# A change to a kernel

A Trainium2 kernel in raw Bass. Each change is traced through the code before it is run; then its result is given, and at the end why.

## The inputs

From the reference program:

~~~python
kernel_name = 'mk_lm_tower_d1_tok_ids512_r4_56e98f'
~~~

The reference program's inputs, by name, type and shape:

~~~text
x: int32 [128, 128]
L0_tok_conv_w: float32 [128, 8000, 3]
L0_attn_ln_g: float32 [128]
L0_attn_ln_b: float32 [128]
L0_attn_Wh: float32 [128, 512]
L0_attn_bh: float32 [512]
L0_attn_Wqk: float32 [128, 128]
L0_attn_bqk: float32 [128]
L0_attn_gamma: float32 [2, 128]
L0_attn_beta: float32 [2, 128]
L0_attn_Wo: float32 [256, 128]
L0_attn_bo: float32 [128]
L0_ffn_ln1_g: float32 [128]
L0_ffn_ln1_b: float32 [128]
L0_ffn_wq: float32 [128, 128]
L0_ffn_wk: float32 [128, 128]
L0_ffn_wv: float32 [128, 128]
L0_ffn_wo: float32 [128, 128]
L0_ffn_ln2_g: float32 [128]
L0_ffn_ln2_b: float32 [128]
L0_ffn_wr: float32 [128, 64]
L0_ffn_w1: float32 [64, 128, 512]
L0_ffn_b1: float32 [64, 512]
L0_ffn_w2: float32 [64, 512, 128]
L0_ffn_b2: float32 [64, 128]
~~~

## The kernel

This version passes the check below. Parts that the changes do not touch are left out, as marked.

~~~python
from contextlib import ExitStack
import numpy as np
import concourse.bass as bass
from concourse import mybir
F32 = mybir.dt.float32
BF16 = mybir.dt.bfloat16
I32 = mybir.dt.int32
U32 = mybir.dt.uint32
ALU = mybir.AluOpType
ACT = mybir.ActivationFunctionType
AX = mybir.AxisListType.X
P = 128
VOCAB = 8000
TAPS = 3
SEQS = 128
G = 4
GROUPS = SEQS // G
N = G * P
HEADS = 8
DH = P // HEADS
E = 64
FF = 512
FC = FF // P
TOKENS = SEQS * P
CAP = 2 * (TOKENS * 2 // E)
SLOTS = E * CAP
ROW = 132
EPS = 1e-5
BACK_PART = 2048
BACK_PARTS = TOKENS * 2 // BACK_PART
NOWHERE = 1 << 24
(C_LNG, C_LNB, C_BQK, C_GA0, C_GA1, C_BE0, C_BE1, C_BG0, C_BG1,
 C_L1G, C_L1B, C_L2G, C_L2B) = range(13)
NVEC = 13
def after(eng, sem, value):
    if not isinstance(value, int) or value > 0:
        eng.wait_ge(sem, value)
def pipelined(eng, body, lag, pairs_from=2):
    for i in range(2 * pairs_from):
        body(i, i // 2, i % 2, lambda l, i=i: 0 <= i - l)
    with eng.Fori(pairs_from, GROUPS // 2) as pair:
        for parity in range(2):
            body(pair * 2 + parity, pair, parity, lambda l: True)
    for i in range(GROUPS, GROUPS + lag):
        body(i, i // 2, i % 2, lambda l, i=i: i - l < GROUPS)
def settle(eng, s):
    eng.sem_inc(s.settled, 1)
class Shared:
    pass
def constants(nc, ctx, s, ins):
    def sb(name, shape, dt=F32):
        return ctx.enter_context(nc.sbuf_tensor(name, shape, dt))
    s.vec = sb("vec", [P, NVEC])
    s.ident = sb("ident", [P, P])
    s.h = sb("h_all", [P, SEQS, P])
    s.gates = sb("gates", [P, SEQS, 2])
    s.counts = sb("counts", [1, E], I32)
    s.expo = sb("expo", [P, 2 * G])
    const_ready = s.const_ready = ctx.enter_context(nc.semaphore("const_ready"))
    s.settled = ctx.enter_context(nc.semaphore("settled"))
    vec_loaded = ctx.enter_context(nc.semaphore("vec_loaded"))
    with nc.Block() as block:
        @block.sync
        def _(sp):
            sp.dma_start(s.vec[:], ins["vecs"]).then_inc(vec_loaded, 16)
            sp.wait_ge(vec_loaded, 16)
        @block.gpsimd
        def _(pool):
            nc.gpsimd.memset(s.ident[:], 1.0).then_inc(const_ready, 1)
            nc.gpsimd.memset(s.expo[:], -0.5).then_inc(const_ready, 1)
            pool.wait_ge(const_ready, 2)
            nc.gpsimd.affine_select(out=s.ident[:], in_=s.ident[:], compare_op=ALU.is_equal, fill=0.0,
                                    base=0, pattern=[[-1, P]], channel_multiplier=1).then_inc(const_ready, 1)
            pool.wait_ge(const_ready, 3)
def phase1(nc, s, ins):
    with ExitStack() as ctx:
        def sb(name, shape, dt=F32):
            return ctx.enter_context(nc.sbuf_tensor("a_" + name, shape, dt))
        def sem(name):
            return ctx.enter_context(nc.semaphore("a_" + name))
# ... lines 81 to 109 left out
        bank = [ctx.enter_context(nc.psum_tensor(f"a_bank{i}", [P, 512], F32)) for i in range(8)]
# ... lines 111 to 121 left out
        LOADS = 6
        PAIR0 = 3
        with nc.Block() as block:
            @block.sync
            def _(sp):
# ... lines 127 to 131 left out
                sp.wait_ge(zero_made, 2)
                with sp.Fori(0, GROUPS) as i:
                    sp.wait_ge(conv_done, i + 1)
                    for part in range(E // GROUPS):
# ... lines 136 to 139 left out
            def _(pool):
# ... lines 141 to 179 left out
                pipelined(pool, body, 1)
            @block.tensor
            def _(pe):
                pe.wait_ge(loaded, 16 * LOADS)
                pe.wait_ge(shift_made, 4)
                def body(i, pair, par, on):
# ... lines 186 to 188 left out
                    if on(2):
                        pe.wait_ge(n_done, g + 1)
                        after(pe, nt_done, g)
                        for t in range(G):
                            last = nc.tensor.transpose(b_n[:, t * P:(t + 1) * P], n[b][:, t, :], s.ident[:])
                        last.then_inc(nt_ps, 1)
                    if on(4):
# ... lines 196 to 198 left out
                        for ch, bk in enumerate((b_vt0, b_vt1)):
                            for t in range(G):
                                sl = slice(t * P, (t + 1) * P)
                                last = nc.tensor.matmul(bk[:, sl], v[d][:, t, ch * P:(ch + 1) * P], at[:, sl],
                                                        start=True, stop=True)
                            last.then_inc(vt_ps, 1)
                    if on(2):
                        pe.wait_ge(nt_done, g + 1)
                        after(pe, vb_done, 2 * g)
                        nc.tensor.matmul(b_x[:], wqk[:], nt[b][:], start=True, stop=True).then_inc(z_ps, 1)
                        nc.tensor.matmul(b_y[:], wh[:, 2 * P:3 * P], nt[b][:], start=True, stop=True).then_inc(g_ps, 1)
                    if on(3):
                        pe.wait_ge(qk_done, 2 * w + 2)
                        after(pe, r_done, w)
                        for t in range(G):
                            sl = slice(t * P, (t + 1) * P)
                            last = nc.tensor.matmul(b_s[:, sl], k[c][:, sl], q[c][:, sl], start=True, stop=True)
                        last.then_inc(sim_ps, 1)
                    if on(2):
                        pe.wait_ge(z_done, g + 1)
                        nc.tensor.matmul(b_x[:], wh[:, 3 * P:4 * P], nt[b][:], start=True, stop=True).then_inc(g_ps, 1)
                    if on(4):
                        pe.wait_ge(vg_done, 2 * x + 2)
                        after(pe, h1_done, x)
                        for t in range(G):
                            for ch in range(2):
                                last = nc.tensor.matmul(b_o[:, t * P:(t + 1) * P], vg[:, ch, t * P:(t + 1) * P],
                                                        wo[:, ch, :], start=(ch == 0), stop=(ch == 1))
                        last.then_inc(o_ps, 1)
                    if on(2):
                        for half, bk in enumerate((b_y, b_x)):
                            pe.wait_ge(g_done, 2 * g + 1 + half)
                            for j in range(2):
                                t = 2 * half + j
                                last = nc.tensor.matmul(bk[:, j * 256:(j + 1) * 256], nt[b][:, t * P:(t + 1) * P],
                                                        wh[:, 0:2 * P], start=True, stop=True)
                            last.then_inc(v_ps, 1)
                    if on(0):
                        pe.wait_ge(emb_in[par], pair * 16 * G + 16 * G)
                        after(pe, h0_done, i)
                        nc.tensor.matmul(b_conv[:], down[:], emb[par][:, :, 0:P], start=True, stop=False)
                        nc.tensor.matmul(b_conv[:], up[:], emb[par][:, :, 2 * P:3 * P], start=False,
                                         stop=True).then_inc(conv_done, 1)
                pipelined(pe, body, 4, PAIR0)
            @block.scalar
            def _(act):
# ... lines 245 to 266 left out
                pipelined(act, body, 3, PAIR0)
            @block.vector
            def _(dve):
                nc.vector.memset(zrow[:], 0.0).then_inc(zero_made, 1)
                dve.wait_ge(zero_made, 1)
                nc.vector.memset(zrow[:, :, P:P + 1].bitcast(I32), NOWHERE).then_inc(zero_made, 1)
                dve.wait_ge(loaded, 16 * LOADS)
                def body(i, pair, par, on):
# ... lines 275 to 277 left out
                    if on(2):
                        dve.wait_ge(nt_ps, g + 1)
                        after(dve, v_ps, 2 * (g - 1))
                        nc.vector.tensor_scalar(nt[b][:], b_n[:], s.vec[:, C_LNG:C_LNG + 1], s.vec[:, C_LNB:C_LNB + 1],
                                                ALU.mult, ALU.add).then_inc(nt_done, 1)
                    if on(4):
                        after(dve, o_ps, x)
                        for ch, bk in enumerate((b_vt0, b_vt1)):
                            dve.wait_ge(vt_ps, 2 * x + 1 + ch)
                            nc.vector.tensor_tensor(vg[:, ch, :], bk[:], gate[y][:, ch, :], ALU.mult).then_inc(vg_done, 1)
                    if on(2):
                        dve.wait_ge(z_done, g + 1)
                        after(dve, sim_ps, g - 1)
                        for dst, ga, be in ((q, C_GA0, C_BE0), (k, C_GA1, C_BE1)):
                            nc.vector.tensor_scalar(dst[b][:], z[b][:], s.vec[:, ga:ga + 1], s.vec[:, be:be + 1],
                                                    ALU.mult, ALU.add).then_inc(qk_done, 1)
                    if on(3):
                        dve.wait_ge(sim_ps, w + 1)
                        after(dve, at_done, w)
                        nc.vector.tensor_scalar(r[:], b_s[:], 0.0, 1.0 / P, ALU.max, ALU.mult).then_inc(r_done, 1)
                    if on(1):
                        m, d = i - 1, 1 - par
                        dve.wait_ge(rs_done, m + 1)
                        after(dve, nt_ps, m - 1)
                        for t in range(G):
                            last = nc.vector.tensor_scalar(n[d][:, t, :], h0[d][:, t, :], mv[d][:, t, 0:1],
                                                           rs[d][:, 1, t:t + 1], ALU.subtract, ALU.mult)
                        last.then_inc(n_done, 1)
                        after(dve, hu_done, m)
                        for t in range(G):
                            last = nc.vector.tensor_scalar(u[:, t, :], h0[d][:, t, :], mv[d][:, t, 0:1],
                                                           rs[d][:, 0, t:t + 1], ALU.subtract, ALU.mult)
                        last.then_inc(u_done, 1)
                        nc.vector.tensor_tensor(hb[:], h0[d][:], bo[:].rearrange("p (t n) -> p t n", t=1).to_broadcast([P, G, P]),
                                                ALU.add).then_inc(hb_done, 1)
                    if on(4):
                        dve.wait_ge(o_ps, x + 1)
                        dve.wait_ge(hu_done, x + 1)
                        hs = s.h[:, bass.ds(x * G, G), :]
                        nc.vector.tensor_tensor(hs, b_o[:].rearrange("p (t n) -> p t n", t=G), hs,
                                                ALU.add).then_inc(h1_done, 1)
                    if on(2):
                        for half, bk in enumerate((b_y, b_x)):
                            dve.wait_ge(v_ps, 2 * g + 1 + half)
                            after(dve, v_done, 2 * (g - 1) + 1 + half)
                            nc.vector.tensor_tensor(
                                vpre[:, 2 * half:2 * half + 2, :], bk[:].rearrange("p (j n) -> p j n", j=2),
                                bv[:].rearrange("p (j n) -> p j n", j=1).to_broadcast([P, 2, 2 * P]),
                                ALU.add).then_inc(vb_done, 1)
                    if on(0):
                        dve.wait_ge(conv_done, i + 1)
                        after(dve, n_done, i - 1)
                        after(dve, hb_done, i - 1)
                        nc.vector.tensor_tensor(h0[par][:], b_conv[:].rearrange("p (t n) -> p t n", t=G),
                                                emb[par][:, :, P:2 * P], ALU.add).then_inc(h0_done, 1)
                        dve.wait_ge(h0_done, i + 1)
                        after(dve, mv_done, G * i)
                        settle(dve, s)
                        for t in range(G):
                            nc.vector.bn_stats(bn[:, t, :], h0[par][:, t, :]).then_inc(bn_done, 1)
                        for t in range(G):
                            dve.wait_ge(bn_done, G * i + t + 1)
                            settle(dve, s)
                            nc.vector.bn_aggr(mv[par][:, t, :], bn[:, t, :]).then_inc(mv_done, 1)
                pipelined(dve, body, 4, PAIR0)
def phase2(nc, s, ins):
    with ExitStack() as ctx:
        def sb(name, shape, dt=F32):
            return ctx.enter_context(nc.sbuf_tensor("b_" + name, shape, dt))
        def two(name, shape, dt=F32):
            return [sb(f"{name}{i}", shape, dt) for i in range(2)]
        def sem(name):
            return ctx.enter_context(nc.semaphore("b_" + name))
# ... lines 351 to 359 left out
        before = sb("before", [P, P], BF16)
# ... lines 361 to 367 left out
        n = two("n", [P, G, P])
        xt = sb("xt", [P, N])
        q = two("q", [P, N])
        k = sb("k", [P, N])
# ... lines 372 to 405 left out
        p_o = ctx.enter_context(nc.psum_tensor("b_o", [P, 512], F32))
        p_r = ctx.enter_context(nc.psum_tensor("b_r", [P, 512], F32))
        b_x = ctx.enter_context(nc.psum_tensor("b_x", [P, 512], F32))
        b_y = ctx.enter_context(nc.psum_tensor("b_y", [P, 512], F32))
        p_s = ctx.enter_context(nc.psum_tensor("b_s", [P, 1024], F32))
        p_t = ctx.enter_context(nc.psum_tensor("b_t", [P, 1024], F32))
        loaded, made, filled = sem("loaded"), sem("made"), sem("filled")
        bn_done, mv_done, ve_done, rs_done, n_done = sem("bn"), sem("mv"), sem("ve"), sem("rs"), sem("n")
        copy_done, nn_done, sum_done = sem("copy"), sem("nn"), sem("sum")
        nt_ps, xt_done, q_ps, q_done, k_ps, k_done = (sem(x) for x in ("nt_ps", "xt", "q_ps", "q", "k_ps", "k"))
        kma_done, kmb_done, v_ps, v_done = sem("kma"), sem("kmb"), sem("v_ps"), sem("v")
        s_ps, mx_done, ex_done, et_ps, eta_done, etb_done, pv_ps = (
# ... lines 418 to 427 left out
        LOADS = 5
        PAIR0 = 4
        HALF = HEADS // 2
        KEYS_ACT = 3
        STEPS = 12
        with nc.Block() as block:
            @block.sync
            def _(sp):
                for dst, src in ((wq, "wq"), (wk, "wk"), (wv, "wv"), (wo, "wo"), (wr, "wr")):
                    sp.dma_start(dst[:], ins[src]).then_inc(loaded, 16)
                sp.wait_ge(loaded, 16 * LOADS)
                sp.wait_ge(zeros_made, 1)
                with sp.Fori(0, BACK_PARTS) as part:
                    sp.wait_ge(wo_ps, (part + 1) * (GROUPS // BACK_PARTS))
                    sp.dma_start(ins["back_parts"][bass.ds(part * P, P)], zeros[:]).then_inc(zeroed, 16)
                sp.wait_ge(zeroed, 16 * BACK_PARTS)
            @block.gpsimd
            def _(pool):
                made_n = [0]
                def make(ins_):
                    ins_.then_inc(made, 1)
                    made_n[0] += 1
# ... lines 450 to 533 left out
                for b in range(2):
                    pool.wait_ge(scattered[b], 16 * 2 * G * (GROUPS // 2))
            @block.tensor
            def _(pe):
                pe.wait_ge(loaded, 16 * LOADS)
                pe.wait_ge(made, s.made2)
                def body(i, pair, par, on):
# ... lines 541 to 543 left out
                    def scores(w, c, t, half):
                        pe.wait_ge(kma_done, 2 * w + half + 1)
                        pe.wait_ge(kmb_done, 2 * w + half + 1)
                        after(pe, ex_done, 2 * (G * w + t) + half - 1)
                        nc.tensor.matmul(p_s[:, half * 512:(half + 1) * 512], q[c][:, t * P:(t + 1) * P],
                                         km[c][:, HALF * half:HALF * half + HALF, t * P:(t + 1) * P],
                                         start=True, stop=True).then_inc(s_ps, 1)
                    def turn(t, half):
                        pe.wait_ge(ex_done, 2 * (G * w + t) + half + 1)
                        after(pe, etb_done if half else eta_done, G * w + t)
                        for hd in range(HALF * half, HALF * half + HALF):
                            last = nc.tensor.transpose(p_t[:, hd * P:(hd + 1) * P], ex[t % 2][:, hd, :], s.ident[:])
                        last.then_inc(et_ps, 1)
                    def weigh(t):
                        pe.wait_ge(eta_done, G * w + t + 1)
                        pe.wait_ge(etb_done, G * w + t + 1)
                        if t == 0:
                            pe.wait_ge(v_done, 2 * w + 2)
                            after(pe, att_done, w)
                        for gr in range(4):
                            for hp in range(2):
                                last = nc.tensor.matmul(p_o[32 * gr:32 * gr + 32, t * P:(t + 1) * P],
                                                        vpad[c][:, t * 4 + gr, hp, :], et[t % 2][:, 2 * gr + hp, :],
                                                        start=(hp == 0), stop=(hp == 1))
                        last.then_inc(pv_ps, 1)
# ... lines 569 to 571 left out
                    if on(2):
                        pe.wait_ge(n_done, g + 1)
                        after(pe, lg_done, r)
                        for t in range(G):
                            last = nc.tensor.transpose(b_y[:, t * P:(t + 1) * P], n[b][:, t, :], s.ident[:])
                        last.then_inc(nt_ps, 1)
                    if on(3):
                        scores(w, c, 1, 1)
                        turn(0, 1)
                    if on(4):
                        pe.wait_ge(att_done, f + 1)
                        pe.wait_ge(rden_done, f + 1)
                        for t in range(G):
                            last = nc.tensor.matmul(p_r[:, t * P:(t + 1) * P], att[:, t * P:(t + 1) * P], wo[:],
                                                    start=True, stop=True)
                        last.then_inc(wo_ps, 1)
                    if on(2):
                        pe.wait_ge(xt_done, g + 1)
                        nc.tensor.matmul(b_y[:], wq[:], xt[:], start=True, stop=True).then_inc(q_ps, 1)
                    if on(3):
                        scores(w, c, 2, 0)
                        turn(1, 0)
                        weigh(0)
                    if on(2):
                        after(pe, v_done, 2 * g)
                        after(pe, x2_done, r)
                        nc.tensor.matmul(b_x[:], wk[:], xt[:], start=True, stop=True).then_inc(k_ps, 1)
                    if on(3):
                        scores(w, c, 2, 1)
# ... lines 601 to 607 left out
                    if on(2):
                        pe.wait_ge(k_done, g + 1)
                        for t in range(G):
                            last = nc.tensor.matmul(b_x[:, t * P:(t + 1) * P], xt[:, t * P:(t + 1) * P], wv[:],
                                                    start=True, stop=True)
                        last.then_inc(v_ps, 1)
                    if on(6):
# ... lines 615 to 617 left out
                        after(pe, cb_done, 2 * o)
                        nc.tensor.matmul(p_r[:, 0:G * E], before[:], ohs[:], start=True, stop=False, skip_group_check=True)
                        for t in range(G):
                            last = nc.tensor.matmul(
                                p_r[:, (t + 1) * E:(G + 1) * E].rearrange("p (t e) -> p t e", e=E), ones[:],
                                ohs[:, t:t + 1, :].to_broadcast([P, G - t, E]), start=False, stop=(t == G - 1),
# ... lines 624 to 631 left out
                    if on(5):
# ... lines 633 to 636 left out
                        for t in range(G):
                            last = nc.tensor.transpose(b_x[:, t * P:(t + 1) * P], rows[1 - par][:, t, 0, 0:P], s.ident[:])
                        last.then_inc(x2_ps, 1)
                    if on(2):
                        scores(g, b, 0, 1)
                    if on(3):
# ... lines 643 to 647 left out
                        for t in range(G):
                            last = nc.tensor.transpose(p_r[:, t * P:(t + 1) * P], rwide[:, t * P:(t + 1) * P], s.ident[:])
                        last.then_inc(r_ps, 1)
                        weigh(3)
                    if on(5):
# ... lines 653 to 656 left out
                        for t in range(G):
                            last = nc.tensor.matmul(b_y[:, t * E:(t + 1) * E], x2t[:, t * P:(t + 1) * P], wr[:],
                                                    start=True, stop=True)
                        last.then_inc(lg_ps, 1)
                pipelined(pe, body, 6, PAIR0)
            @block.scalar
            def _(act):
                act.wait_ge(made, s.made2)
                def body(i, pair, par, on):
# ... lines 666 to 668 left out
                    def exps(w, c, t, half):
                        act.wait_ge(mx_done, 2 * (G * w + t) + half + 1)
                        after(act, et_ps, 2 * (G * w + t) + half - 3)
                        if t == 0:
                            after(act, rsum_done, w - 1)
                        for hd in range(HALF * half, HALF * half + HALF):
                            last = nc.scalar.activation(ex[t % 2][:, hd, :], p_s[:, hd * P:(hd + 1) * P], ACT.Exp,
                                                        bias=mx[t % 2][:, hd:hd + 1],
                                                        accum_out=sums[c][:, t * HEADS + hd:t * HEADS + hd + 1])
                        last.then_inc(ex_done, 1)
                    def one_head_keys(half):
                        for hd in range(HALF * half, HALF * half + KEYS_ACT):
                            last = nc.scalar.activation(km[b][:, hd, :], k[:], ACT.Copy, scale=headmask[:, hd:hd + 1])
                        last.then_inc(kma_done, 1)
                    def eta(t):
                        act.wait_ge(et_ps, 2 * (G * w + t) + 1)
                        after(act, pv_ps, G * w + t - 1)
                        nc.scalar.copy(et[t % 2][:, 0:4, :], p_t[:, 0:512].rearrange("p (h n) -> p h n", h=4)).then_inc(eta_done, 1)
                    if on(2):
                        act.wait_ge(nt_ps, g + 1)
                        after(act, v_ps, g)
                        nc.scalar.activation(xt[:], b_y[:], ACT.Identity, bias=s.vec[:, C_L1B:C_L1B + 1],
                                             scale=s.vec[:, C_L1G:C_L1G + 1]).then_inc(xt_done, 1)
                    if on(3):
# ... lines 693 to 741 left out
                pipelined(act, body, 6, PAIR0)
            @block.vector
            def _(dve):
                V = nc.vector
                V.memset(zeros[:], 0.0).then_inc(zeros_made, 1)
                dve.wait_ge(made, s.made2)
                def stats(src, bnb, mvb, bn_sem, mv_sem, k0):
                    after(dve, mv_sem, G * k0)
                    settle(dve, s)
                    for t in range(G):
                        V.bn_stats(bnb[:, t, :], src(t)).then_inc(bn_sem, 1)
                    for t in range(G):
                        dve.wait_ge(bn_sem, G * k0 + t + 1)
                        settle(dve, s)
                        V.bn_aggr(mvb[:, t, :], bnb[:, t, :]).then_inc(mv_sem, 1)
                def body(i, pair, par, on):
# ... lines 758 to 760 left out
                    def maxes(w, t, half):
                        dve.wait_ge(s_ps, 2 * (G * w + t) + half + 1)
                        after(dve, ex_done, 2 * (G * w + t) + half - 3)
                        V.tensor_reduce(mx[t % 2][:, HALF * half:HALF * half + HALF],
                                        p_s[:, half * 512:(half + 1) * 512].rearrange("p (h n) -> p h n", h=HALF), AX,
                                        ALU.max, negate=True).then_inc(mx_done, 1)
                    def one_head_keys(half):
                        for hd in range(HALF * half + KEYS_ACT, HALF * half + HALF):
                            last = V.tensor_scalar(km[b][:, hd, :], k[:], headmask[:, hd:hd + 1], None, ALU.mult)
                        last.then_inc(kmb_done, 1)
                    def etb(t):
                        dve.wait_ge(et_ps, 2 * (G * w + t) + 2)
                        after(dve, pv_ps, G * w + t - 1)
                        V.tensor_copy(et[t % 2][:, 4:8, :], p_t[:, 512:1024].rearrange("p (h n) -> p h n", h=4)).then_inc(etb_done, 1)
                    count = [0]
                    def stepped(ins_):
                        count[0] += 1
                        ins_.then_inc(step, 1)
                    def steps_done(group=o):
                        dve.wait_ge(step, STEPS * group + count[0])
                    if on(3):
                        maxes(w, 1, 0)
# ... lines 783 to 790 left out
                    if on(7):
                        z, count[0] = i - 7, STEPS - 4
                        dve.wait_ge(el_done, z + 1)
                        stepped(V.tensor_scalar(gs[:], el[:], 1.0, None, ALU.add))
# ... lines 795 to 799 left out
                        stepped(V.tensor_tensor(s.gates[:, bass.ds(z * G, G), :], gg[:],
                                                keep[:].rearrange("p (t k) -> p t k", k=2), ALU.mult))
                        count[0] = 0
                    if on(6):
                        dve.wait_ge(lg_done, o + 1)
# ... lines 805 to 857 left out
                    if on(2):
                        dve.wait_ge(v_ps, g + 1)
                        after(dve, pv_ps, G * (g - 1))
                        for hp in range(2):
                            V.tensor_copy(vpad[b][:, :, hp, 16 * hp:16 * hp + 16],
                                          b_x[:].rearrange("p (a k d) -> p a k d", k=2, d=DH)[:, :, hp, :]).then_inc(v_done, 1)
                    if on(1):
                        m, d = i - 1, 1 - par
                        dve.wait_ge(rs_done, 2 * m + 2)
                        after(dve, nt_ps, m - 1)
                        for t in range(G):
                            last = V.tensor_scalar(n[d][:, t, :], s.h[:, bass.ds(m * G + t, 1), :].rearrange("p a n -> p (a n)"),
                                                   mv[d][:, t, 0:1], rs[d][:, 1, t:t + 1], ALU.subtract, ALU.mult)
                        last.then_inc(n_done, 1)
                    if on(2):
                        maxes(g, 0, 0)
                    if on(6):
                        dve.wait_ge(cum_ps, o + 1)
                        V.tensor_tensor(cb[:], p_r[:, 0:G * E].rearrange("p (t e) -> p t e", e=E),
                                        base[:].rearrange("p (a e) -> p a e", a=1).to_broadcast([P, G, E]),
                                        ALU.add).then_inc(cb_done, 1)
                        dve.wait_ge(cb_done, 2 * o + 1)
                        V.tensor_tensor(base[:], p_r[:, G * E:(G + 1) * E], base[:], ALU.add).then_inc(cb_done, 1)
                        dve.wait_ge(cb_done, 2 * o + 2)
                    if on(3):
                        dve.wait_ge(ex_done, 2 * G * (w + 1))
                        V.reciprocal(rsum[:], sums[c][:]).then_inc(rsum_done, 1)
                        dve.wait_ge(rsum_done, w + 1)
                        after(dve, r_ps, w)
                        V.tensor_copy(rwide[:].rearrange("p (a d) -> p a d", d=DH),
                                      rsum[:].rearrange("p (a d) -> p a d", d=1).to_broadcast([P, G * HEADS, DH])
                                      ).then_inc(rwide_done, 1)
                    if on(2):
                        maxes(g, 0, 1)
                    if on(3):
                        etb(3)
                    if on(6):
                        stepped(V.tensor_tensor(
                            pm[:].rearrange("p (t k) e -> p t k e", k=2), oh[:].rearrange("p (t k) e -> p t k e", k=2),
                            cb[:].rearrange("p t (a e) -> p t a e", a=1).to_broadcast([P, G, 2, E]), ALU.mult))
                        steps_done()
                        stepped(V.tensor_reduce(pos[:], pm[:], AX, ALU.add))
                        steps_done()
                        stepped(V.tensor_scalar(keep[:], pos[:], float(CAP), None, ALU.is_lt))
                        stepped(V.scalar_tensor_tensor(slot[:], ixf[:].rearrange("p t k -> p (t k)"), float(CAP), pos[:],
                                                       ALU.mult, ALU.add))
                        steps_done()
                        stepped(V.tensor_scalar(far[:], keep[:], -float(NOWHERE), float(NOWHERE), ALU.mult, ALU.add))
                        steps_done()
                        V.tensor_tensor(sidx[par][:], slot[:], far[:], ALU.add).then_inc(slot_done, 1)
                    if on(3):
                        dve.wait_ge(pv_ps, G * w + G)
                        dve.wait_ge(rden_done, w + 1)
                        after(dve, wo_ps, w)
                        V.tensor_tensor(att[:], p_o[:], rden[:], ALU.mult).then_inc(att_done, 1)
                pipelined(dve, body, 7, PAIR0)
                dve.wait_ge(cb_done, 2 * GROUPS)
                V.tensor_copy(s.counts[:], base[0:1, :]).then_inc(counted, 1)
                dve.wait_ge(counted, 1)
def phase3(nc, s, ins):
    UNIT = ((0, 1), (1, 1), (2, 2), (4, 4))
    NU = len(UNIT)
    BUFS = 4
    assert sum(n for _, n in UNIT) * P == CAP
    with ExitStack() as ctx:
        def sb(name, shape, dt=F32):
            return ctx.enter_context(nc.sbuf_tensor("c_" + name, shape, dt))
        def sem(name):
            return ctx.enter_context(nc.semaphore("c_" + name))
        b1 = sb("b1", [P, E * FC])
        w12 = [sb(f"w12_{i}", [P, 2 * FF + P]) for i in range(BUFS)]
        xin = [sb(f"xin{i}", [P, CAP // P, ROW]) for i in range(BUFS)]
        dest = [sb(f"dest{i}", [P, CAP // P], I32) for i in range(BUFS)]
        xt = [sb(f"xt{i}", [P, CAP]) for i in range(2)]
        ht = [sb(f"ht{i}", [P, FC, CAP]) for i in range(2)]
        y = [sb(f"y{i}", [P, CAP // P, P]) for i in range(2)]
        p_x, p_y = ([ctx.enter_context(nc.psum_tensor(f"c_{x}{i}", [P, 512], F32)) for i in range(2)] for x in ("px", "py"))
        p_h = [ctx.enter_context(nc.psum_tensor(f"c_ph{i}", [P, 512], F32)) for i in range(FC)]
        b_loaded = sem("b_loaded")
        w_loaded = [sem(f"w_loaded{i}") for i in range(BUFS)]
        x_loaded = [[sem(f"x_loaded{i}_{u}") for u in range(NU)] for i in range(BUFS)]
        sent = [sem(f"sent{u}") for u in range(NU)]
        buffers_sent = sem("buffers_sent")
        x_ps, xt_done, dest_done, h_ps, ht_done, y_ps, y_done = (
            sem(x) for x in ("x_ps", "xt", "dest", "h_ps", "ht", "y_ps", "y"))
        def experts(body, eng, lag):
            regs = [eng.alloc_register(f"rows{r}") for r in range(4)]
            def step(i, quad, ph, on):
                if on(0):
                    eng.load(regs[ph], s.counts[0:1, bass.ds(i, 1)])
                body(i, quad, ph, on, lambda l: regs[(ph - l) % 4])
            for i in range(4):
                step(i, i // 4, i % 4, lambda l, i=i: 0 <= i - l)
            with eng.Fori(1, E // 4) as quad:
                for ph in range(4):
                    step(quad * 4 + ph, quad, ph, lambda l: True)
            for i in range(E, E + lag):
                step(i, i // 4, i % 4, lambda l, i=i: i - l < E)
        def later_units(eng, count, work, skipped):
            with eng.If_cmp(count, UNIT[1][0] * P, "IS_GT"):
                work(1)
                with eng.If_cmp(count, UNIT[2][0] * P, "IS_GT"):
                    work(2)
                    with eng.If_cmp(count, UNIT[3][0] * P, "IS_GT"):
                        work(3)
                    with eng.Else():
                        skipped(3)
                with eng.Else():
                    skipped(2)
            with eng.Else():
                skipped(1)
        def counting(eng, done, e, steps=1):
            def skipped(u):
                eng.wait_ge(done, (e * NU + u) * steps)
                eng.sem_inc(done, (NU - u) * steps)
            return skipped
        with nc.Block() as block:
            @block.sync
            def _(sp):
                sp.dma_start(b1[:], ins["b1"]).then_inc(b_loaded, 16)
                def body(e, quad, ph, on, count):
                    after(sp, x_ps, NU * (e - BUFS) + NU)
                    after(sp, dest_done, NU * (e - BUFS) + NU)
                    def load(u):
                        first, n = UNIT[u]
                        sp.dma_start(xin[ph][:, first:first + n, :],
                                     ins["slots"][bass.ds(e * CAP + first * P, n * P)].rearrange("(p t) n -> p t n", t=n)
                                     ).then_inc(x_loaded[ph][u], 16)
                    def skipped(u):
                        for v in range(u, NU):
                            sp.sem_inc(x_loaded[ph][v], 16)
                    load(0)
                    after(sp, y_done, NU * (e - BUFS) + NU)
                    sp.dma_start(w12[ph][:],
                                 ins["w12"][bass.ds(e, 1)].rearrange("a p f -> p (a f)")).then_inc(w_loaded[ph], 16)
                    later_units(sp, count(0), load, skipped)
                experts(body, sp, 0)
            @block.tensor
            def _(pe):
                def body(i, quad, ph, on, count):
                    def turn(u):
                        e, b = i, ph
                        first, n = UNIT[u]
                        pe.wait_ge(x_loaded[b][u], 16 * quad + 16)
                        after(pe, xt_done, NU * e + u - 1)
                        for t in range(n):
                            last = nc.tensor.transpose(p_x[u % 2][:, t * P:(t + 1) * P], xin[b][:, first + t, 0:P], s.ident[:])
                        last.then_inc(x_ps, 1)
                    def layer1(u):
                        e, b = i - 1, (ph - 1) % 4
                        first, n = UNIT[u]
                        cols = slice(first * P, (first + n) * P)
                        pe.wait_ge(xt_done, NU * e + u + 1)
                        if u == 0:
                            pe.wait_ge(w_loaded[b], 16 * (quad + (ph - 1) // 4) + 16)
                            after(pe, ht_done, FC * NU * e)
                        for ch in range(FC):
                            if u > 0:
                                pe.wait_ge(ht_done, FC * (NU * e + u - 1) + ch + 1)
                            nc.tensor.matmul(p_h[ch][:, 0:n * P], w12[b][:, 0:FF].rearrange("p (f c) -> p c f", c=FC)[:, ch, :],
                                             xt[b % 2][:, cols], start=True, stop=True).then_inc(h_ps, 1)
                    def layer2(u):
                        e, b = i - 2, (ph - 2) % 4
                        first, n = UNIT[u]
                        pe.wait_ge(ht_done, FC * (NU * e + u) + FC)
                        after(pe, y_done, NU * e + u - 1)
                        for t in range(n):
                            for ch in range(FC):
                                last = nc.tensor.matmul(p_y[u % 2][:, t * P:(t + 1) * P],
                                                        ht[b % 2][:, ch, (first + t) * P:(first + t + 1) * P],
                                                        w12[b][:, FF + ch * P:FF + (ch + 1) * P], start=(ch == 0), stop=(ch == FC - 1))
                        last.then_inc(y_ps, 1)
                    if on(1):
                        layer1(0)
                    if on(2):
                        layer2(0)
                    if on(0):
                        turn(0)
                    if on(1):
                        later_units(pe, count(1), layer1, counting(pe, h_ps, i - 1, FC))
                    if on(2):
                        later_units(pe, count(2), layer2, counting(pe, y_ps, i - 2))
                    if on(0):
                        later_units(pe, count(0), turn, counting(pe, x_ps, i))
                experts(body, pe, 2)
            @block.scalar
            def _(act):
                act.wait_ge(b_loaded, 16)
                def body(i, quad, ph, on, count):
                    def gelu(u):
                        e, b = i - 1, (ph - 1) % 2
                        first, n = UNIT[u]
                        if u == 0:
                            after(act, y_ps, NU * (e - 2) + NU)
                        for ch in range(FC):
                            act.wait_ge(h_ps, FC * (NU * e + u) + ch + 1)
                            settle(act, s)
                            nc.scalar.activation(ht[b][:, ch, first * P:(first + n) * P], p_h[ch][:, 0:n * P],
                                                 ACT.Gelu_apprx_tanh, bias=b1[:, bass.ds(e * FC + ch, 1)]).then_inc(ht_done, 1)
                    if on(1):
                        gelu(0)
                        later_units(act, count(1), gelu, counting(act, ht_done, i - 1, FC))
                experts(body, act, 1)
            @block.vector
            def _(dve):
                def body(i, quad, ph, on, count):
                    def affine(u):
                        e, b = i, ph % 2
                        first, n = UNIT[u]
                        if u == 0:
                            after(dve, h_ps, FC * (NU * (e - 2) + NU))
                        dve.wait_ge(x_ps, NU * e + u + 1)
                        nc.vector.tensor_scalar(xt[b][:, first * P:(first + n) * P], p_x[u % 2][:, 0:n * P],
                                                s.vec[:, C_L2G:C_L2G + 1], s.vec[:, C_L2B:C_L2B + 1],
                                                ALU.mult, ALU.add).then_inc(xt_done, 1)
                    def result(u):
                        e, b = i - 2, (ph - 2) % 4
                        first, n = UNIT[u]
                        dve.wait_ge(y_ps, NU * e + u + 1)
                        if u == 0:
                            after(dve, buffers_sent, e - 1)
                        nc.vector.tensor_tensor(y[b % 2][:, first:first + n, :],
                                                p_y[u % 2][:, 0:n * P].rearrange("p (t n) -> p t n", t=n),
                                                w12[b][:, 2 * FF:].rearrange("p (t n) -> p t n", t=1).to_broadcast([P, n, P]),
                                                ALU.add).then_inc(y_done, 1)
                    if on(0):
                        affine(0)
                    if on(2):
                        result(0)
                    if on(2):
                        later_units(dve, count(2), result, counting(dve, y_done, i - 2))
                    if on(0):
                        later_units(dve, count(0), affine, counting(dve, xt_done, i))
                experts(body, dve, 2)
            @block.gpsimd
            def _(pool):
                issued = [pool.alloc_register(f"issued{u}") for u in range(NU)]
                for reg in issued:
                    pool.reg_mov(reg, 0)
                def body(i, quad, ph, on, count):
                    def keep_dest(u):
                        e, b = i, ph
                        first, n = UNIT[u]
                        pool.wait_ge(x_loaded[b][u], 16 * quad + 16)
                        settle(pool, s)
                        nc.gpsimd.tensor_copy(dest[b][:, first:first + n],
                                              xin[b][:, first:first + n, P:P + 1].bitcast(I32).rearrange("p t a -> p (t a)")
                                              ).then_inc(dest_done, 1)
                    def send(u):
                        e, b = i - 2, (ph - 2) % 4
                        first, n = UNIT[u]
                        pool.wait_ge(y_done, NU * e + u + 1)
                        pool.wait_ge(dest_done, NU * e + u + 1)
                        settle(pool, s)
                        for t in range(first, first + n):
                            nc.gpsimd.indirect_dma_start(
                                ins["back"], bass.IndirectOffsetOnAxis(ap=dest[b][:, t:t + 1], axis=0),
                                y[b % 2][:, t, :], None, bounds_check=2 * TOKENS - 1, oob_is_err=False).then_inc(sent[u], 16)
                        pool.reg_add(issued[u], issued[u], 16 * n)
                    def landed(u):
                        pool.wait_ge(sent[u], issued[u])
                        settle(pool, s)
                    if on(3):
                        landed(0)
                        later_units(pool, count(3), landed, lambda u: None)
                        pool.sem_inc(buffers_sent, 1)
                    if on(0):
                        keep_dest(0)
                        later_units(pool, count(0), keep_dest, counting(pool, dest_done, i))
                    if on(2):
                        send(0)
                        later_units(pool, count(2), send, lambda u: None)
                experts(body, pool, 3)
def phase4(nc, s, ins, out):
    BUFS = 4
    with ExitStack() as ctx:
        def sb(name, shape, dt=F32):
            return ctx.enter_context(nc.sbuf_tensor("d_" + name, shape, dt))
        def sem(name):
            return ctx.enter_context(nc.semaphore("d_" + name))
        got = [sb(f"got{i}", [P, G, 2, P]) for i in range(BUFS)]
        second = [sb(f"second{i}", [P, G, P]) for i in range(2)]
        part = [sb(f"part{i}", [P, G, P]) for i in range(2)]
# ... lines 1141 to 1143 left out
        stored = [sem(f"stored{i}") for i in range(BUFS)]
        def groups(eng, body):
            for i in range(BUFS):
                body(i, 0, i)
            with eng.Fori(1, GROUPS // BUFS) as quad:
                for ph in range(BUFS):
                    body(quad * BUFS + ph, quad, ph)
        with nc.Block() as block:
            @block.sync
            def _(sp):
                def body(i, quad, ph):
                    after(sp, res_done, i - BUFS + 1)
                    sp.dma_start(got[ph][:], ins["back_tokens"][:, bass.ds(i * G, G)]).then_inc(got_in[ph], 16)
                groups(sp, body)
            @block.scalar
            def _(act):
                def body(i, quad, ph):
                    act.wait_ge(got_in[ph], 16 * quad + 16)
                    after(act, res_done, i - 1)
                    for t in range(G):
                        last = nc.scalar.activation(second[ph % 2][:, t, :], got[ph][:, t, 1, :], ACT.Copy,
                                                    scale=s.gates[:, bass.ds(i * G + t, 1), 1])
                    last.then_inc(second_done, 1)
                groups(act, body)
            @block.vector
            def _(dve):
                def body(i, quad, ph):
                    dve.wait_ge(got_in[ph], 16 * quad + 16)
                    for t in range(G):
                        last = nc.vector.scalar_tensor_tensor(
                            part[ph % 2][:, t, :], got[ph][:, t, 0, :], s.gates[:, bass.ds(i * G + t, 1), 0],
                            s.h[:, bass.ds(i * G + t, 1), :].rearrange("p a n -> p (a n)"), ALU.mult, ALU.add)
                    last.then_inc(part_done, 1)
                    dve.wait_ge(part_done, i + 1)
                    dve.wait_ge(second_done, i + 1)
                    after(dve, stored[ph], 16 * quad)
                    nc.vector.tensor_tensor(res[ph][:], part[ph % 2][:], second[ph % 2][:], ALU.add).then_inc(res_done, 1)
                groups(dve, body)
            @block.gpsimd
            def _(pool):
                def body(i, quad, ph):
                    pool.wait_ge(res_done, i + 1)
                    settle(pool, s)
                    pool.dma_start(out[:, bass.ds(i * G, G)], res[ph][:]).then_inc(stored[ph], 16)
                groups(pool, body)
                for b in range(BUFS):
                    pool.wait_ge(stored[b], 16 * (GROUPS // BUFS))
_DRAM = ["table", "ids", "vecs", "Wh", "bh", "bo", "Wqk", "Wo", "wq", "wk", "wv", "wo", "wr", "w12", "b1"]
def build(nc, ins, out):
    slots = nc.dram_tensor("slots", [SLOTS, ROW], F32).ap()
    back = nc.dram_tensor("back", [2 * TOKENS, P], F32).ap()
# ... lines 1195 to 1199 left out
    s = Shared()
    with ExitStack() as ctx:
        constants(nc, ctx, s, ins)
        phase1(nc, s, ins)
# ... lines 1204 to 1206 left out
def kernel(**inputs):
# ... lines 1208 to 1226 left out
    ins = {k: nc.dram_tensor("in_" + k, arrays[k].shape, mybir.dt.from_np(arrays[k].dtype), kind="ExternalInput").ap()
           for k in _DRAM}
    out = nc.dram_tensor("out", [SEQS, P, P], F32, kind="ExternalOutput").ap()
# ... lines 1230 to 1233 left out
~~~

## The check

Each version is built for the chip and then run in the instruction-level simulator with its race detector on. The run must end, and the outputs must be finite and agree with the reference within bounds. A version can fail by a data race, a semaphore race, a deadlock, NaN or inf, wrong values, a read of memory that it has not written, or a refusal by the build. The simulator fills memory that was never written with NaN and refuses most reads of bytes that still belong to an earlier tile.

## Change 1, to the kernel above

~~~diff
--- before.py
+++ after.py
@@ -915,7 +915,7 @@
                 V.tensor_copy(s.counts[:], base[0:1, :]).then_inc(counted, 1)
                 dve.wait_ge(counted, 1)
 def phase3(nc, s, ins):
-    UNIT = ((0, 1), (1, 1), (2, 2), (4, 4))
+    UNIT = ((0, 1), (1, 1), (2, 2), (4, 2), (6, 2))
     NU = len(UNIT)
     BUFS = 4
     assert sum(n for _, n in UNIT) * P == CAP
@@ -953,19 +953,13 @@
                     step(quad * 4 + ph, quad, ph, lambda l: True)
             for i in range(E, E + lag):
                 step(i, i // 4, i % 4, lambda l, i=i: i - l < E)
-        def later_units(eng, count, work, skipped):
-            with eng.If_cmp(count, UNIT[1][0] * P, "IS_GT"):
-                work(1)
-                with eng.If_cmp(count, UNIT[2][0] * P, "IS_GT"):
-                    work(2)
-                    with eng.If_cmp(count, UNIT[3][0] * P, "IS_GT"):
-                        work(3)
-                    with eng.Else():
-                        skipped(3)
+        def later_units(eng, count, work, skipped, u=1):
+            if u < NU:
+                with eng.If_cmp(count, UNIT[u][0] * P, "IS_GT"):
+                    work(u)
+                    later_units(eng, count, work, skipped, u + 1)
                 with eng.Else():
-                    skipped(2)
-            with eng.Else():
-                skipped(1)
+                    skipped(u)
         def counting(eng, done, e, steps=1):
             def skipped(u):
                 eng.wait_ge(done, (e * NU + u) * steps)
~~~

### Trace

1. The diff, hunk by hunk.
 - `UNIT` goes from four to five entries: the last pair `(4, 4)` becomes `(4, 2), (6, 2)`. `NU` goes from 4 to 5. Touched: every count scaled by `NU` (`x_ps`, `xt_done`, `dest_done`, `h_ps`, `ht_done`, `y_ps`, `y_done`), the lists `x_loaded` and `sent`, the `issued` registers, and the bank choices `p_x[u % 2]`, `p_y[u % 2]`.
 - `later_units` becomes recursive over `u`, with the same `If_cmp`/`Else` nesting and one more level.

2. Sizes. The units sum to 1+1+2+2+2 = 8, and 8·128 = 1024. `CAP` is 2·(16384·2/64) = 1024, so the assert holds. The widest unit is now 2·128 = 256 columns of a 512-column bank. SBUF tensors are sized by `CAP`, not by `NU`, so none grows. Semaphores grow by 4 (`x_loaded`) and 1 (`sent`); the Trainium skill gives 256 per core, and phase 3 uses 1+4+20+5+1+7 of its own. Pool uses one more register, for 4+5 allocated by name.

3. Recursion. For `u=1` it emits `If_cmp(count, 128)`, `work(1)`, then recurses; at `u=4` the threshold is 768; at `u=5` nothing is emitted. Each `Else` follows its own `If` directly and calls `skipped(u)`. This is the old nesting, one level deeper. Closed.

4. Does the data still reach the right rows? `load(3)` takes slots 512 to 767 and `load(4)` takes 768 to 1023 of an expert, each by `(p t) n -> p t n` with `t=2`. The destination index travels in column `P` of the same row, and `keep_dest` and `send` use the same `first:first + n`. A different interleaving inside a unit therefore changes no result.

5. Skip counts. Take `e=3` with count 600: units 0 to 3 run and unit 4 is skipped. `skipped(4)` waits for `xt_done >= 19` and adds 1, giving 20 = 5·4. With count 100, `skipped(1)` waits for 16 and adds 4, again 20. For `h_ps`, `steps=4`: it waits for (15+4)·4 = 76 and adds 4. On SP, `skipped(u)` adds 16 to each remaining `x_loaded[ph][v]`. All totals close at `NU` per expert.

6. Reuse of whole-expert buffers. `xin` waits on `x_ps >= 5(e-4)+5` and `dest_done` alike. `xt` waits on `h_ps >= 4·(5(e-2)+5)`, `ht` on `y_ps >= 5(e-2)+5`, `y` on `buffers_sent`. Each scales with `NU` and names the end of the earlier expert. `p_h` is guarded per channel by `ht_done`, with `4·5·e` at `u=0`, which covers all of the previous expert. These close.

7. The two-bank ring `p_x`. `turn(u)` runs `after(pe, xt_done, NU * e + u - 1)` and then transposes into `p_x[u % 2]`. The wait allows one unit to be outstanding, which is right only if consecutive units alternate banks. In the old sequence, banks ran 0,1,0,1 | 0,1,0,1. With `NU=5` they run 0,1,0,1,0 | 0,1,0,1,0. Unit 4 of expert e and unit 0 of expert e+1 are adjacent and both use bank 0.

8. Numbers at that seam, `e=10`. Unit 4 is the 55th unit, and `affine(4)` raises `xt_done` to 55. `turn(0)` of expert 11 waits for `xt_done >= 5·11+0-1 = 54`, which `affine(3)` of expert 10 already supplies. So `turn(0)` may write columns 0 to 127 of `p_x[0]` while `affine(4)` of expert 10 has yet to read columns 0 to 255 of it.

9. Does another wait order the two? On PE, between `turn(4)` of 10 and `turn(0)` of 11 stand `layer1(0)` of 10 and `layer2(0)` of 9. The first waits for `xt_done >= 51`, for `w_loaded`, and for `ht_done` up to expert 9. The second waits for `ht_done` of expert 9 unit 0 and `y_done >= 44`. On DVE, `affine(4)` of 10 is the last instruction of its iteration, after `result` of expert 8, so `y_done` tops out at 45 before it. None of these waits implies that `affine(4)` has finished. `x_loaded` of 11 comes from SP, which runs up to four experts ahead. The seam is unordered.

10. When unit 4 is skipped, is there any fault? Then bank 0 was last used by unit 2 or unit 0, and 54 covers it. So the race needs an expert with count above 768. `s.counts` holds `base`, the uncapped totals per expert. The mean is 32768/64 = 512, so one expert of 64 must exceed it by half. The inputs that decide this are not printed. A learned-style router with fixed random columns and a layer-norm bias spreads its experts well beyond sampling noise, and the kernel keeps twice the mean as capacity, so at least one such expert among 64 is likely.

11. `p_y` has the same seam: `layer2(0)` of e waits for `y_done >= 5e-1`, while unit 4 of e-1 sits in `p_y[0]`. Here `turn(2)` of expert e+1, earlier on PE, waits for `affine(1)` of e+1, which follows `result(4)` of e-1 on DVE. That orders it when expert e+1 runs unit 2. Only small experts and the last ones, where no `turn` remains, are left open; `e=63` after a full 62 is one.

12. Consequences at the seam. TensorE writing and VectorE reading one bank and quadrant at the same time is a `PSUM_COLLISION` by the Trainium skill's page on PSUM, and the affine could also take the next expert's rows. A race detector meets the unordered pair whether or not the timing corrupts a value. No deadlock arises: every wait value is reached, since it is weaker than needed rather than stronger.

13. Weighing. Splitting, skip counts, recursion and buffer reuse hold. The odd `NU` breaks the `u % 2` alternation in `p_x`, and less often in `p_y`. Given any expert above 768 rows, the pair `turn(0)` of e+1 against `affine(4)` of e is unordered, which points to a data race on PSUM. The remaining chance of passing is that no expert fills its fifth unit.

Verdict before the run: it fails with a data race (chance of passing: 17 in 100).

### Result

The version failed with a data race.

~~~text
PsumBankConflict: PSUM bank conflict (core 0): PE WRITE(c_px0) and the earlier DVE READ(c_px0) both use PSUM bank 0, partitions 0-31, and nothing orders them: the earlier instruction is DVE instruction #3074 and engine PE is only synchronized with DVE instructions through #3073.
Prior Instruction I-11137 : DVE TensorScalarPtr wait:S[c_x_ps]>=R[DVE_tmp_11134] out=[dt.float32@c_xt0_set+768:[[1024, 128], [1, 256]]] in=[dt.float32@c_px0_set:[[512, 128], [1, 256]], dt.float32@vec_set+11:[[13, 128], [1, 1]], dt.float32@vec_set+12:[[13, 128], [1, 1]]] op0=AluOpType.mult reverse0=False op1=AluOpType.add reverse1=False apply_transpose=False is_tensor_scalar_addr=False is_scalar_tensor_tensor=False is_tensor_tensor_scan=False negate_second_output=False  update:S[c_xt]++1
Current Instruction I-9035 :  PE Matmult wait:S[c_xt]>=R[PE_tmp_9032] out=[dt.float32@c_px0_set:[[512, 128], [1, 128]]] in=[dt.float32@ident_set:[[128, 128], [1, 128]], dt.float32@c_xin3_set:[[1056, 128], [1, 128]]] start_tensor_calc=True stop_tensor_calc=True is_transpose=True tile_size=(128, 128) tile_position=(0, 0)  update:S[c_x_ps]++1
~~~

## Trying a fix

Steps 7 and 8 found it: the prior read at `c_xt0_set+768`, 256 wide, is `affine(4)` of an even expert, DVE instruction #3074; the PE write from `c_xin3` is the next expert's `turn(0)`, synchronized only through #3073. `p_y` repeats the slip, as step 11 says.

~~~diff
--- before.py
+++ after.py
@@ -996,5 +996,5 @@
                         after(pe, xt_done, NU * e + u - 1)
                         for t in range(n):
-                            last = nc.tensor.transpose(p_x[u % 2][:, t * P:(t + 1) * P], xin[b][:, first + t, 0:P], s.ident[:])
+                            last = nc.tensor.transpose(p_x[(NU * b + u) % 2][:, t * P:(t + 1) * P], xin[b][:, first + t, 0:P], s.ident[:])
                         last.then_inc(x_ps, 1)
                     def layer1(u):
@@ -1018,5 +1018,5 @@
                         for t in range(n):
                             for ch in range(FC):
-                                last = nc.tensor.matmul(p_y[u % 2][:, t * P:(t + 1) * P],
+                                last = nc.tensor.matmul(p_y[(NU * b + u) % 2][:, t * P:(t + 1) * P],
                                                         ht[b % 2][:, ch, (first + t) * P:(first + t + 1) * P],
                                                         w12[b][:, FF + ch * P:FF + (ch + 1) * P], start=(ch == 0), stop=(ch == FC - 1))
@@ -1062,5 +1062,5 @@
                             after(dve, h_ps, FC * (NU * (e - 2) + NU))
                         dve.wait_ge(x_ps, NU * e + u + 1)
-                        nc.vector.tensor_scalar(xt[b][:, first * P:(first + n) * P], p_x[u % 2][:, 0:n * P],
+                        nc.vector.tensor_scalar(xt[b][:, first * P:(first + n) * P], p_x[(NU * b + u) % 2][:, 0:n * P],
                                                 s.vec[:, C_L2G:C_L2G + 1], s.vec[:, C_L2B:C_L2B + 1],
                                                 ALU.mult, ALU.add).then_inc(xt_done, 1)
@@ -1072,5 +1072,5 @@
                             after(dve, buffers_sent, e - 1)
                         nc.vector.tensor_tensor(y[b % 2][:, first:first + n, :],
-                                                p_y[u % 2][:, 0:n * P].rearrange("p (t n) -> p t n", t=n),
+                                                p_y[(NU * b + u) % 2][:, 0:n * P].rearrange("p (t n) -> p t n", t=n),
                                                 w12[b][:, 2 * FF:].rearrange("p (t n) -> p t n", t=1).to_broadcast([P, n, P]),
                                                 ALU.add).then_inc(y_done, 1)
~~~

Each `b` has its expert's parity, so `NU * b + u` gives the parity of the running unit number on both engines. Banks then alternate across experts, and the existing waits for `NU * e + u - 1` cover the last unit in the same bank, skipped units included. No count, tensor or wait changes, so a new deadlock is unlikely. The remaining risk is a second fault that the early stop concealed; the other whole-expert waits scale with `NU`. Chance of passing: 93 in 100.

The patched version passed the check.

The run confirms that the new bank choice removes the reported conflict and that no second fault showed on these inputs; the patched version was not run on a chip. The patch cures the fault: it changes only the bank index and gives up neither the five-unit split nor any overlap. The two `p_y` lines were not tested alone, so their need rests on the code. Two phrases above need mending: the prior instruction reads `c_px0`, and `c_xt0_set+768` is where it writes; and the whole-expert wait on `buffers_sent` does not scale with `NU`.

## Why change 1 failed

The rule comes from the code: `after(pe, xt_done, NU * e + u - 1)` lets the unit before stay unread, so adjacent units need different banks, across experts too. With `NU` 4, the last unit took bank 1 and the next unit 0 took bank 0, which protected the same lines. A chip could be harmed too: the Trainium skill's PSUM page says a TensorE write and a VectorE read on one bank and quadrant at once raise an error and spoil the read.

The trace in hindsight. The trace's verdict was right. Steps 7 to 9 decided it: adjacent units share a bank, and the wait for 54 omits the 55th unit.

Step 11 is false in "`turn(2)` of expert e+1, earlier on PE, waits for `affine(1)` of e+1". Its wait is for `xt_done` 5(e+1)+1, which `affine(0)` supplies, and on DVE `affine(0)` comes before `result(4)` of e-1. `turn(3)` is the first to need `affine(1)`, so "Only small experts" should reach counts up to 512. No message shown reports this `p_y` seam; the patched version removes it by the same parity in `layer2` and `result`.

Step 10's "likely" was a guess on unprinted inputs. The message settles that some expert ran its fifth unit.

Step 6 is false in "Each scales with `NU`" for `buffers_sent`: `pool.sem_inc(buffers_sent, 1)` adds one per expert, so the wait for `e - 1` is right for any `NU`.

To carry over. When a change alters the number of units per round in a two-buffer ring indexed by the unit within the round, check the last unit of one round against the first of the next: an odd count puts both in one bank, and a wait that allows one outstanding unit no longer protects it.
